# A change to a kernel

A Trainium2 kernel in raw Bass. Each change is traced through the code before it is run; then its result is given, and at the end why.

## The inputs

From the reference program:

~~~python
kernel_name = 'mk_prb_d2_jaxref_r8_2f1d19'
~~~

The reference program's inputs, by name, type and shape:

~~~text
L0_attn_x: float32 [8, 512, 128]
L0_attn_Wq: float32 [128, 128]
L0_attn_bq: float32 [128]
L0_attn_Wk: float32 [2, 128, 128]
L0_attn_bk: float32 [2, 128]
L0_attn_Wv: float32 [2, 128, 128]
L0_attn_bv: float32 [2, 128]
L0_attn_Wo: float32 [128, 128]
L0_attn_bo: float32 [128]
L0_attn_ln_g: float32 [128]
L0_attn_ln_b: float32 [128]
L0_ffn_router_w: float32 [8, 128]
L0_ffn_router_b: float32 [8]
L0_ffn_expert_w: float32 [8, 128, 128]
L0_ffn_expert_b: float32 [8, 128]
L1_attn_wq: float32 [128, 128]
L1_attn_wk: float32 [128, 128]
L1_attn_wv: float32 [128, 128]
L1_attn_wgq: float32 [128, 64]
L1_attn_wgk: float32 [128, 64]
L1_attn_wgv: float32 [128, 64]
L1_attn_r_out_w: float32 [64, 128]
L1_attn_gate_local_w: float32 [16, 8]
L1_attn_gate_remote_w: float32 [16, 8]
L1_attn_w_out: float32 [128, 128]
L1_ffn_gate_w: float32 [8, 128]
L1_ffn_w1: float32 [8, 128, 512]
L1_ffn_b1: float32 [8, 512]
L1_ffn_w2: float32 [8, 512, 128]
L1_ffn_b2: float32 [8, 128]
~~~

## The kernel

This version passes the check below. Parts that the changes do not touch are left out, as marked.

~~~python
from contextlib import ExitStack
import concourse.bass as bass
from concourse import mybir
F32 = mybir.dt.float32
BF16 = mybir.dt.bfloat16
I32 = mybir.dt.int32
ALU = mybir.AluOpType
ACT = mybir.ActivationFunctionType
AX = mybir.AxisListType.X
P = 128
EPS = 1e-5
NEG = -1e30
# ... lines 13 to 15 left out
        self.eng, self.sem, self.n = eng, sem, 0
# ... lines 17 to 28 left out
def build(nc, d, out, sorted0, sorted1, ydram):
    B, S, C = d["L0_attn_x"].shape
    E = d["L0_ffn_router_w"].shape[0]
    F = d["L1_ffn_w1"].shape[2]
# ... lines 33 to 35 left out
    T = S // P
    NT = B * T
    FC = F // P
    ROW = C + 2
    NT0 = sorted0.shape[0] // P
    NT1 = sorted1.shape[0] // P
    NT1U = NT1 - 1
# ... lines 43 to 54 left out
    with ctx:
        def sb(name, shape, dt=F32):
            return ctx.enter_context(nc.sbuf_tensor(name, shape, dt))
        def sem(name):
            return ctx.enter_context(nc.semaphore(name))
        x_all = sb("x_all", [P, NT, C])
        xr_all = sb("xr_all", [P, NT, ROW])
        xnT_all = sb("xnT_all", [C, B * (W + S)])
        w2 = sb("w2", [P, E * FC, C])
        b1T = sb("b1T", [P, E * FC])
# ... lines 65 to 71 stand in the diff
        lower = sb("lower", [P, P], BF16)
        block1 = sb("block1", [P, H])
# ... lines 74 to 90 left out
        ones_row = sb("ones_row", [1, P])[:, :]
        bv_bc = sb("bv_bc", [P, NK, C])
        rb_bc = sb("rb_bc", [P, E])
# ... lines 94 to 102 stand in the diff
        wgq = sb("wgq", [C, 2 * LAT])
        wgk = sb("wgk", [C, 2 * LAT])
        wgv = sb("wgv", [C, LAT])
        rout = sb("rout", [2 * LAT, 2, C])
        wout = sb("wout", [C, C])
# ... lines 108 to 126 left out
        kidx = sb("kidx", [P, NT1])
        cmp_ = sb("cmp_", [P, NT1 * E])
# ... lines 129 to 131 left out
        kexp = sb("kexp", [P, NT1])
        expert = sb("expert", [P, 2, NT1], I32)
# ... lines 134 to 139 left out
        SPACE = 20620
        arena = sb("arena", [P, SPACE + E * F])
        w1 = arena[:, SPACE:SPACE + E * F].rearrange("p (e f) -> p e f", e=E)
# ... lines 143 to 145 left out
        def view(n, parts=P, dt=F32):
            a = arena[0:parts, at[0]:at[0] + n]
            at[0] += n
            assert at[0] <= limit[0], at[0]
            return a if dt == F32 else a.bitcast(dt)
        psum = ctx.enter_context(nc.psum_tensor("psum", [P, 8, 512], F32))
# ... lines 152 to 154 left out
        s_w3 = sem("s_w3")
        s_const = sem("s_const")
        s_pool = sem("s_pool")
        s_pre = [sem(f"s_pre{n}") for n in range(2)]
        s_chain = sem("s_chain")
        s_achain = sem("s_achain")
# ... lines 161 to 166 stand in the diff
        s_xn = sem("s_xn")
        s_tp = sem("s_tp")
# ... lines 169 to 191 left out
        start_views()
        raw = view(6 * C).rearrange("p (n c) -> p n c", n=6)
# ... lines 194 to 202 stand in the diff
                eng.dma_start(dst, src).then_inc(sem_, 16)
        def x_loads(sp):
            for b in range(B):
                sp.dma_start(x_all[:, b * T:(b + 1) * T, :], x_v[:, b * T:(b + 1) * T, :]).then_inc(s_x[b], 16)
        def setup_loads(act):
            load_list(act, s_w, [
# ... lines 209 to 214 left out
                (raw_e, d["L0_ffn_expert_w"].rearrange("e o c -> o e c")),
                (raw_b, d["L1_ffn_b1"].rearrange("e (j f) -> (e j) f", f=P)),
# ... lines 217 to 227 stand in the diff
            load_list(sp, s_w2, [
                (glr[:, 0, :], d["L1_attn_gate_local_w"].rearrange("h e -> (h e)").partition_broadcast(P)),
                (glr[:, 1, :], d["L1_attn_gate_remote_w"].rearrange("h e -> (h e)").partition_broadcast(P)),
# ... lines 231 to 233 left out
                (wgq[:, 0:LAT], d["L1_attn_wgq"]),
                (wgk[:, 0:LAT], d["L1_attn_wgk"]),
# ... lines 236 to 255 stand in the diff
            ch.after(g.memset(onesb[:, :], 1.0))
            ch.after(g.memset(b3[:, :], 0.0))
            ch.after(g.memset(ones_row, 1.0))
            ch.after(g.memset(xnT_all[:, :].rearrange("p (b n) -> p b n", b=B)[:, :, 0:W], 0.0))
            ch.after(g.memset(pre_row, 0.0))
# ... lines 261 to 276 left out
            ch.after(g.iota(kidx[:, :], pattern=[[1, NT1]], base=0, channel_multiplier=0,
                            allow_small_or_imprecise_dtypes=True))
            ch.sync()
            def keep(view, pattern, base, mult, fill=0.0, op=ALU.is_ge):
                ch.link(g.affine_select(out=view, in_=view, compare_op=op, fill=fill, base=base, pattern=pattern,
                                        channel_multiplier=mult))
            keep(ident[:, :], [[-1, P]], 0, 1, 1.0, ALU.not_equal)
            ch.link(g.iota(pre_row[:, C + 1:C + 2].bitcast(I32), pattern=[[0, 1]], base=BAD_ROW,
# ... lines 285 to 301 left out
            ch.link(g.tensor_tensor(tmp, ident[:, 0:64], ident[:, 64:P], ALU.add))
            ch.link(g.tensor_tensor(tmp[:, 0:32], tmp[:, 0:32], tmp[:, 32:64], ALU.add))
            ch.link(g.tensor_tensor(tmp[:, 0:16], tmp[:, 0:16], tmp[:, 16:32], ALU.add))
# ... lines 305 to 310 stand in the diff
                pe.transpose(psum[:, 3, i * C:(i + 1) * C], raw[:, i, :], ident[:, :])
            pe.transpose(psum[:, 2, 0:C], raw[:, 4, :], ident[:, :])
            pe.transpose(psum[:, 4, C:2 * C], raw[:, 5, :], ident[:, :])
            for i in range(2):
                pe.transpose(psum[:, 4, 2 * C + i * E:2 * C + (i + 1) * E], raw_r[:, i, :], ident[0:E, 0:E])
            mm = pe.transpose(psum[:, 4, 3 * C:3 * C + E * FC], raw_b, ident[0:E * FC, 0:E * FC])
            mm.then_inc(s_tr, 1)
            for e in range(E):
                mm = pe.transpose(psum[:, 5 + e // 4, (e % 4) * C:(e % 4 + 1) * C], raw_e[:, e, :], ident[:, :])
            mm.then_inc(s_tr, 1)
        def setup_pe_bias(pe):
            pe.wait_ge(s_seta, 2)
            pe.wait_ge(s_setv, 4)
            pe.matmul(psum[0:1, 2, C:2 * C], lnb[:, :], woT[:, :], start=True, stop=False)
            pe.matmul(psum[0:1, 2, C:2 * C], ones_row[:, 0:1], bo_row[:, :], start=False, stop=True).then_inc(s_tr, 1)
        def setup_act(act):
            act.wait_ge(s_w, 16 * N_W)
# ... lines 328 to 334 left out
            act.activation(weT, psum[:, 5:7, :].rearrange("p a (b c) -> p (a b) c", c=C), ACT.Copy).then_inc(s_seta, 1)
        N_SETA = 5
        def setup_dve(v):
            v.wait_ge(s_tr, 1)
            v.tensor_tensor(wqT[:, :], psum[:, 3, 0:C], ident[:, :], ALU.add).then_inc(s_setv, 1)
            v.tensor_tensor(wkT.rearrange("p (k c) -> p k c", k=NK),
                            psum[:, 3, C:3 * C].rearrange("p (k c) -> p k c", k=NK),
                            ident[:, :].unsqueeze(1).to_broadcast([P, NK, C]), ALU.add).then_inc(s_setv, 1)
            v.tensor_tensor(wvT[:, 0, :], psum[:, 3, 3 * C:4 * C], ident[:, :], ALU.add).then_inc(s_setv, 1)
# ... lines 344 to 370 stand in the diff
            v.wait_ge(s_const, 3)
            ch.link(v.tensor_reduce(head_m[:, :], block1[:, :].rearrange("p (g h) -> p h g", g=G), AX, ALU.add))
            ch.after(v.tensor_scalar(head_m[:, :], head_m[:, :], SCORE, None, ALU.mult))
            ch.after(v.tensor_scalar(gk_m[:, :], block1[0:64, :], SCORE, None, ALU.mult))
            ch.after(v.tensor_scalar(wgk[:, 0:LAT], wgk[:, 0:LAT], NL / S, None, ALU.mult))
            ch.after(v.tensor_scalar(wgv[:, :], wgv[:, :], NL / S, None, ALU.mult))
            ch.after(v.tensor_scalar(wout[:, :], wout[:, :], 0.5, None, ALU.mult))
            ch.link(v.tensor_tensor(glr[:, :, :], glr[:, :, :], wq1[:, :].unsqueeze(1).to_broadcast([C, 2, C]),
                                    ALU.mult))
# ... lines 380 to 382 left out
            v.engine_nop().then_inc(s_l1, 1)
# ... lines 384 to 392 left out
        s_yl = [sem(f"s_yl{r}") for r in range(4)]
        s_yu = sem("s_yu")
        s_rn = sem("s_rn")
        NP2 = B // 2
        def flat(a, n):
            return a[:, n:n + 1, :].rearrange("p a c -> p (a c)")
        def variances(v, ch, i):
# ... lines 400 to 402 left out
            ch.after(v.tensor_tensor(rs, me, mo, ALU.subtract))
            ch.link(v.tensor_tensor(q, qe, qo, ALU.add))
            ch.link(v.tensor_tensor(rs, rs, rs, ALU.mult))
            ch.link(v.scalar_tensor_tensor(out=rs, in0=rs, scalar=C / 4.0, in1=q, op0=ALU.mult, op1=ALU.add))
            v.tensor_scalar(rs, rs, 1.0 / C, EPS, ALU.mult, ALU.add).then_inc(s_stat, 1)
        def inverses(v, ch, i):
            m, rs = (a[:, i * 2 * T:(i + 1) * 2 * T] for a in (mean, rstd))
            ch.link(v.reciprocal(rs, rs))
            ch.link(v.scalar_tensor_tensor(out=m, in0=m, scalar=-0.5, in1=rs, op0=ALU.mult, op1=ALU.mult))
# ... lines 412 to 460 left out
        def root(act, layer, i):
            rs = rstd[:, i * 2 * T:(i + 1) * 2 * T]
            act.wait_ge(s_stat, i + (NP2 * layer + 1))
# ... lines 464 to 476 left out
        def gather_pool(g, p):
            for b in (2 * p, 2 * p + 1):
                if p >= 2:
                    g.wait_ge(s_yu, 2 * (p - 1))
                for t in range(T):
                    g.indirect_dma_start(out=yl[b % 4][:, t, :], out_offset=None, in_=ydram[0:NT0 * P, :],
                                         in_offset=bass.IndirectOffsetOnAxis(ap=slot[:, 0, b * T + t:b * T + t + 1],
                                                                             axis=0),
                                         bounds_check=NT0 * P - 1, oob_is_err=False).then_inc(s_yl[b % 4], 16)
        def norm1_statistics(v, ch, i):
            for b in (2 * i, 2 * i + 1):
                v.wait_ge(s_yl[b % 4], 64 * (i // 2 + 1))
# ... lines 489 to 499 left out
        def norm1_inverses(v, ch, i):
            v.wait_ge(s_root, NP2 + i + 1)
            inverses(v, ch, i)
            v.engine_nop().then_inc(s_rn, 1)
# ... lines 504 to 519 left out
        def route_first(v, ch):
            ch.link(v.tensor_reduce(top[:, :], lg[:, :, :], AX, ALU.max))
            ch.link(v.tensor_tensor(ra[:, :, :], lg[:, :, :], bc_e(top[:, :]), ALU.subtract))
            v.engine_nop().then_inc(s_rt, 1)
# ... lines 524 to 529 left out
        def route_mask(v, ch, layer):
# ... lines 531 to 534 left out
            v.engine_nop().then_inc(s_rt, 1)
# ... lines 536 to 555 left out
        def route_slots(v, ch, layer):
            nt = NT1 if layer else NT0
            c3 = cmp_[:, 0:E * NT].rearrange("p (e t) -> p e t", e=E)
            ch.link(v.tensor_tensor(c3, cnt[:, :].unsqueeze(2).to_broadcast([P, E, NT]),
                                    big_t[:, :].unsqueeze(1).to_broadcast([P, E, NT]), ALU.is_gt))
# ... lines 561 to 569 left out
            ch.link(v.tensor_tensor(dst2[:, :], src2[:, :], cnt[:, :], ALU.subtract))
            ch.link(v.tensor_scalar(dst2[:, :], dst2[:, :], float(P), None, ALU.mult))
            ch.link(v.tensor_tensor(rd[:, :, :], rd[:, :, :], dst2[:, :].unsqueeze(1).to_broadcast([P, NT, E]),
                                    ALU.add))
            for c, m in ((0, m1), (1, m2))[:layer + 1]:
                ch.link(v.tensor_tensor(rc[:, :, :], rd[:, :, :], m[:, :, :], ALU.mult))
                ch.link(v.tensor_reduce(slotf[:, :], rc[:, :, :], AX, ALU.add))
                ch.link(v.tensor_copy(slot[:, c, :], slotf[:, :]))
            v.engine_nop().then_inc(s_slot, 1)
            c4 = cmp_[:, 0:nt * E].rearrange("p (k e) -> p k e", e=E)
            ch.link(v.tensor_tensor(c4, kidx[:, 0:nt].unsqueeze(2).to_broadcast([P, nt, E]),
                                    src2[:, :].unsqueeze(1).to_broadcast([P, nt, E]), ALU.is_ge))
            ch.link(v.tensor_reduce(kexp[:, 0:nt], c4, AX, ALU.add))
            ch.link(v.tensor_scalar(expert[:, layer, 0:nt], kexp[:, 0:nt], float(E - 1), None, ALU.min))
            v.engine_nop().then_inc(s_exp, 1)
        def routing0_dve(v):
# ... lines 586 to 593 left out
            v.engine_nop().then_inc(s_rt, 1)
# ... lines 595 to 599 left out
        def routing0_pe(pe):
            pe.wait_ge(s_rt, 2)
            m = mb[:, :, :].rearrange("p t e -> p (t e)")
            pe.matmul(psum[:, 6, 0:NT * E], lower[:, :], m, start=True, stop=True)
            pe.matmul(psum[:, 7, 0:NT * E], onesb[:, 0:P], m, start=True, stop=True).then_inc(s_rps, 1)
        def scatter_pool(g, layer, choice, dst):
            g.wait_ge(s_slot, layer + 1)
            g.wait_ge(s_xn, B * (layer + 1))
# ... lines 608 to 616 stand in the diff
        NKN = T * NK * H
        NQN = T * H
# ... lines 619 to 626 left out
        a_uq = [view(S) for _ in range(2)]
        a_tk = [view(2 * S) for _ in range(2)]
        a_sq = [view(S) for _ in range(2)]
# ... lines 630 to 632 left out
        a_kh = [view(2 * S).rearrange("p (t k c) -> p t k c", t=T, k=NK) for _ in range(2)]
# ... lines 634 to 639 left out
        g_y = [view(4 * C).rearrange("p (j c) -> p j c", j=4) for _ in range(2)]
        g_xT = [view(4 * P) for _ in range(2)]
        g_x = [view(4 * C).rearrange("p (j c) -> p j c", j=4) for _ in range(3)]
        a_o = [view(S).rearrange("p (t c) -> p t c", t=T) for _ in range(2)]
        yl = [view(T * C).rearrange("p (t c) -> p t c", t=T) for _ in range(4)]
# ... lines 645 to 648 left out
        (a_q, a_tqr, a_uqr, a_zqr, a_sqr, a_nsq, a_nsu, a_k, a_tkr, a_ukr, a_k2r, a_red, a_root, b_all) = (
            sem(n) for n in ("a_q a_tqr a_uqr a_zqr a_sqr a_nsq a_nsu a_k a_tkr a_ukr a_k2r a_red a_root "
# ... lines 651 to 672 left out
        def group_turn_pe(pe, k):
# ... lines 674 to 676 left out
            for j in range(4):
                mm = pe.transpose(psum[:, 1, j * P:(j + 1) * P], g_x[k % 3][:, j, :], ident[:, :])
            mm.then_inc(g_xTp, 1)
        def group_turn_act(act, k):
# ... lines 681 to 683 left out
            act.activation(g_xT[k % 2], psum[:, 1, :], ACT.Copy).then_inc(g_xTr, 1)
        def group_pe(pe, k):
            if k:
                pe.wait_ge(g_yr, k)
# ... lines 688 to 699 stand in the diff
            if k >= 2:
                act.wait_ge(g_st[k % 2], 16 * (k // 2))
            act.activation(g_y[k % 2].rearrange("p j c -> p (j c)"), psum[:, 3, :], ACT.Copy).then_inc(g_yr, 1)
        def feat_pe(pe, prev, cur):
            if cur:
                b, r = batch(cur), cur[0] % 2
                pe.wait_ge(a_uqr, b + 1)
                pe.matmul(psum[:, r, :], b3[:, 0:C], onesb[:, :], start=True, stop=False)
                pe.matmul(psum[:, r, :], wqT[:, :], xnT(b), start=False, stop=True).then_inc(a_q, 1)
                pe.wait_ge(a_ukr, b + 1)
                for t in range(T):
                    o = psum[:, 2 + 2 * r + t // 2, (t % 2) * 2 * C:(t % 2 + 1) * 2 * C]
# ... lines 712 to 721 stand in the diff
                for t in range(T):
                    mm = pe.matmul(psum[:, 6 + r, t * H:(t + 1) * H], a_sq[r][:, t * P:(t + 1) * P],
# ... lines 724 to 727 left out
        def feat_act(act, prev, cur):
            if cur:
                b, r = batch(cur), cur[0] % 2
                act.wait_ge(a_q, b + 1)
                act.wait_ge(a_zqr, b + 1)
                act.activation(a_uq[r], psum[:, r, :], ACT.Tanh, scale=0.5).then_inc(a_tqr, 1)
                act.wait_ge(a_k, b + 1)
                act.wait_ge(a_ukr, b + 1)
                act.activation(a_tk[r], keys_psum(r), ACT.Tanh, scale=0.5).then_inc(a_tkr, 1)
            if prev:
                b = batch(prev)
                act.wait_ge(a_ukr, b + 3)
                act.wait_ge(a_red, b + 1)
                act.activation(a_k2, a_uk[:, bass.ds(b * 2 * S, 2 * S)], ACT.Square, bias=1.0).then_inc(a_k2r, 1)
# ... lines 742 to 746 left out
        def feat_dve(v, prev, cur):
            if cur:
                b, r = batch(cur), cur[0] % 2
                v.wait_ge(a_tqr, b + 1)
                v.scalar_tensor_tensor(out=a_uq[r], in0=a_uq[r], scalar=1.0, in1=psum[:, r, :], op0=ALU.add,
                                       op1=ALU.mult).then_inc(a_uqr, 1)
                v.wait_ge(a_uqr, b + 3)
                v.tensor_scalar(a_zqs[:, bass.ds(b * S, S)], a_uq[r], 1.0, None, ALU.add).then_inc(a_zqr, 1)
                v.wait_ge(a_tkr, b + 1)
                v.scalar_tensor_tensor(out=a_uk[:, bass.ds(b * 2 * S, 2 * S)], in0=a_tk[r], scalar=1.0,
                                       in1=keys_psum(r), op0=ALU.add, op1=ALU.mult).then_inc(a_ukr, 1)
            if prev:
                b, r = batch(prev), prev[0] % 2
                v.wait_ge(a_k2r, b + 1)
                v.tensor_reduce(a_nn[:, bass.ds(b * NN, NKN)], a_k2.rearrange("p (n e) -> p n e", e=HD), AX,
                                ALU.add).then_inc(a_red, 1)
                v.wait_ge(a_nsq, b + 2)
                v.tensor_copy(a_nn[:, bass.ds(b * NN + NKN, NQN)], psum[:, 6 + r, 0:NQN]).then_inc(a_nsu, 1)
        def roots_act(act):
            act.wait_ge(a_red, 1 + B)
            act.wait_ge(a_nsu, 2 + B)
            act.activation(a_nn, a_nn, ACT.Sqrt).then_inc(a_root, 1)
        def roots_dve(v):
# ... lines 770 to 772 left out
            v.wait_ge(a_zqr, 2 + B)
            v.wait_ge(a_sqr, B)
            v.sem_inc(b_all, 1)
        def state_pe(pe, three, two, one, turn, work):
            if two:
                b, r = batch(two), two[0] % 2
                pe.wait_ge(b_gs, b + 1)
                for k in range(NK):
                    mm = pe.transpose(psum[:, 2, k * C:(k + 1) * C], a_G[:, k, 0:C], ident[:, :])
# ... lines 782 to 791 left out
            if three:
                b = batch(three)
                pe.wait_ge(b_on, b + 1)
                for t in range(T):
                    mm = pe.transpose(psum[:, 6, t * P:(t + 1) * P], a_on[:, t, :], ident[:, :])
# ... lines 797 to 808 left out
                group_turn_pe(pe, k)
            if three:
# ... lines 811 to 817 stand in the diff
                                   start=False, stop=(t == T - 1), skip_group_check=True)
                mm.then_inc(b_wo, 1)
            if one:
                b, r = batch(one), one[0] % 2
                pe.wait_ge(b_kh, b + 1)
                for k in range(NK):
                    for t in range(T):
                        mm = pe.matmul(psum[:, 0, k * NG:(k + 1) * NG], a_kh[r][:, t, k, :],
                                       xr_all[:, bass.ds(b * T + t, 1), 0:NG].rearrange("p a c -> p (a c)"),
# ... lines 827 to 860 left out
        def state_dve(v, three, two, one):
            ch = Chain(v, s_chain)
            if three:
                v.wait_ge(b_sq, batch(three) + 1)
                ch.link(v.reciprocal(a_rl[:, :], a_ve[:, :]))
                v.scalar_tensor_tensor(out=a_nb[:, :], in0=mv4[:, :, 0], scalar=-1.0, in1=a_rl[:, :], op0=ALU.mult,
                                       op1=ALU.mult).then_inc(b_rl, 1)
# ... lines 868 to 872 left out
            if two:
# ... lines 874 to 882 left out
                v.tensor_tensor(a_bd, a_s[:, 0, :], bmask[:, :, :].rearrange("p h e -> p (h e)"),
                                ALU.mult).then_inc(b_bd, 1)
# ... lines 885 to 887 left out
            if one:
                b, r = batch(one), one[0] % 2
                v.scalar_tensor_tensor(out=a_kh[r].rearrange("p t k (h e) -> p (t k h) e", e=HD),
                                       in0=a_uk[:, bass.ds(b * 2 * S, 2 * S)].rearrange("p (n e) -> p n e", e=HD),
                                       scalar=1.0, in1=a_kn[:, :].unsqueeze(2).to_broadcast([P, NKN, HD]),
                                       op0=ALU.add, op1=ALU.mult).then_inc(b_kh, 1)
# ... lines 894 to 954 left out
        def ffn_sp(sp):
            sv = sorted1.rearrange("(n p) c -> p n c", p=P)
            def step(k, i, r):
                t = tile(k, i, r, -2)
                if t:
# ... lines 960 to 964 left out
                    sp.dma_start(f_w1[rr % 4], w1[:, bass.ds(e, 1), :].rearrange("p a f -> p (a f)")).then_inc(
                        f_w[rr % 4], 16)
                t = tile(k, i, r, 0)
                if t:
# ... lines 969 to 974 left out
                    sp.dma_start(f_x[rr], sv[:, bass.ds(n, 1), :].rearrange("p a c -> p (a c)")).then_inc(
                        f_ld[rr], 16)
            steps(sp, 0, 2, step)
        def ffn_pe(pe):
            def step(k, i, r):
                t = tile(k, i, r, 1)
                if t:
                    n, u, rr = t
                    pe.wait_ge(f_ld[rr], (u + 1) * 16)
                    pe.transpose(psum[:, rr % 2, 0:P], f_x[rr][:, 0:C], ident[:, :]).then_inc(f_xTp, 1)
# ... lines 985 to 1044 left out
        def ffn_pool(g):
            def step(k, i, r):
                t = tile(k, i, r, 0)
                if t:
# ... lines 1049 to 1053 left out
                    g.indirect_dma_start(out=ydram, out_offset=bass.IndirectOffsetOnAxis(
# ... lines 1055 to 1061 left out
        c_kz = [view(G * XP).rearrange("p (h n) -> p h n", h=G) for _ in range(2)]
        c_gq = [view(S) for _ in range(2)]
        c_gk = [view(LH * NL).rearrange("p (n h) -> p n h", h=LH) for _ in range(2)]
        c_gv = [view(G * LH * (HD + 1)).rearrange("p (j h e) -> p j h e", j=G, h=LH) for _ in range(2)]
        c_lg = view(S)
        c_lsx = [view(512) for _ in range(2)]
        c_sx = [view(512) for _ in range(2)]
        c_p = [view(512) for _ in range(2)]
        c_pp = [view(512) for _ in range(2)]
        c_pc = [view(512) for _ in range(2)]
        c_lp = [view(512) for _ in range(2)]
        c_lpT = [view(512) for _ in range(2)]
# ... lines 1074 to 1076 left out
        c_t = [view(T * 2 * H).rearrange("p (a n) -> p a n", a=2) for _ in range(2)]
# ... lines 1078 to 1081 left out
        c_v = [view((NB + 1) * G * HE).rearrange("p (n g h e) -> p n g h e", n=NB + 1, g=G, h=G) for _ in range(2)]
        c_q = [mix0[:, k * S:(k + 1) * S] for k in range(2)]
        c_xp8 = wkv[:, :]
        c_cb, c_cbT = mix0[:, 2 * S:3 * S], mix0[:, 3 * S:4 * S]
# ... lines 1086 to 1091 left out
        def ring_uses():
            seq = list(first)
            for b in range(B):
                for half, names in enumerate((even, odd)):
                    for n in names:
                        owner = b + (n[0] == "+") - (n[0] == "-")
                        if 0 <= owner < B:
                            seq.append((n.lstrip("+-"), owner))
                    seq += behind.get((b, half), [])
            seq += [(n, B - 1) for n in ("remT", "remo", "cbT", "out")]
            return {use: k for k, use in enumerate(seq)}
# ... lines 1103 to 1108 stand in the diff
            k = uses_of[name, b]
            return psum[:, 4 + k % 4, :], r_rdy[k % 4], r_free[k % 4], k // 4 + 1
# ... lines 1111 to 1114 left out
        def emptied(eng, name, b):
            _, _, free, n = slot_of(name, b)
            eng.wait_ge(free, n)
        def attn1_init(g, r):
            ch = Chain(g, s_pool)
            g.sem_clear(s_pool)
# ... lines 1121 to 1134 left out
            ch.after(g.tensor_copy(c_v[r].rearrange("p n g h e -> p (n g) h e")[:, :, :, HD],
                                   quad[:, :].unsqueeze(1).to_broadcast([P, (NB + 1) * G, G])))
            ch.link(g.tensor_copy(c_gv[r][:, :, :, HD:HD + 1],
                                  gm[:, :].unsqueeze(1).unsqueeze(3).to_broadcast([P, G, LH, 1])))
            g.engine_nop().then_inc(c_init, 1)
        def attn1_pe(pe):
# ... lines 1141 to 1145 left out
            def rows_turned(b):
                pe.wait_ge(s_xn, B + b + 1)
                o, rdy = begin("xT", b)
                for t in range(T):
                    mm = pe.transpose(o[:, t * P:(t + 1) * P], xr_all[:, b * T + t, 0:C], ident[:, :])
                mm.then_inc(rdy, 1)
            def logits(i):
                emptied(pe, "xT", 2 * i + 1)
                o, rdy = begin("lg", i)
                for t in range(2 * T):
                    mm = pe.matmul(o[:, t * E:(t + 1) * E], xnT(2 * i + t // T, t % T * P, (t % T + 1) * P),
                                   rwT[:, 1, :], start=True, stop=True, skip_group_check=True)
# ... lines 1158 to 1162 left out
            def routing1():
# ... lines 1164 to 1167 left out
                pe.matmul(o[:, NT * E:2 * NT * E], onesb[:, 0:P], m, start=True, stop=True).then_inc(rdy, 1)
            def project(name, b):
# ... lines 1170 to 1180 left out
                elif name == "G":
                    for n in range(NB):
                        k, t = n % G, n // G
                        og = o[W * k:W * k + W, 0:T * 2 * H].rearrange("p (a t h) -> p a t h", a=2, t=T)
                        mm = pe.matmul(og[:, :, t, :], xnT(b, n * W, (n + 1) * W),
                                       wg16[:, :, :].rearrange("p a h -> p (a h)"), start=True, stop=True,
                                       skip_group_check=True)
                elif name == "GX":
# ... lines 1189 to 1192 left out
                    mm = pe.matmul(o[:, G * LAT:G * LAT + NL], wgk[:, :], c_xp, start=True, stop=True,
                                   skip_group_check=True)
# ... lines 1195 to 1198 left out
            def scores(u):
# ... lines 1200 to 1204 left out
                if u:
                    pe.wait_ge(c_sxr, 2 * u)
                for tt in range(2):
                    for k in range(G):
# ... lines 1209 to 1214 left out
                        if n == 0:
                            for g in range(G):
                                row = slice(W * g, W * g + W)
                                o = psum[0:W, g, 0:256].rearrange("p (h c m) -> p h c m", h=G, c=2)
                                mm = pe.matmul(o[:, :, 0, :], eye32[row, :], negs[row, :], start=False, stop=True,
                                               skip_group_check=True)
# ... lines 1221 to 1334 left out
        def attn1_act(act):
# ... lines 1336 to 1370 left out
            def pooled_rows(b):
                if b < B:
                    act.wait_ge(c_xpr, 2 * b + 1)
                    act.activation(c_xp8.rearrange("p (n h) -> p n h", h=LH),
                                   c_xp.unsqueeze(2).to_broadcast([C, NL, LH]), ACT.Copy).then_inc(c_xpr, 1)
# ... lines 1376 to 1379 left out
            def probs(b, t):
# ... lines 1381 to 1383 left out
                act.wait_ge(c_sxr, j + 1)
# ... lines 1385 to 1461 left out
                    logits(2)
# ... lines 1463 to 1468 stand in the diff
                    v.tensor_reduce(c_xp, xnT(b).rearrange("p (n e) -> p n e", n=NL), AX, ALU.add).then_inc(c_xpr, 1)
            def latent_operands(b):
                if b < B:
                    o, free = filled(v, "GX", b)
                    v.tensor_tensor(c_gk[b % 2][0:LAT, :, :],
                                    o[0:LAT, G * LAT:G * LAT + NL].unsqueeze(2).to_broadcast([LAT, NL, LH]),
                                    gk_m[:, 0:LH].unsqueeze(1).to_broadcast([LAT, NL, LH]), ALU.mult)
                    v.tensor_tensor(c_gv[b % 2][:, :, :, 0:HD],
                                    o[:, 0:G * LAT].rearrange("p (j h e) -> p j h e", j=G, h=LH),
                                    gm[:, :].unsqueeze(1).unsqueeze(3).to_broadcast([P, G, LH, HD]),
                                    ALU.mult).then_inc(free, 1)
            def window_softmax(u):
# ... lines 1481 to 1483 left out
                for tt in range(2):
# ... lines 1485 to 1487 left out
                    ch.link(v.copy_predicated(cur, later[:, :].bitcast(I32).unsqueeze(1).unsqueeze(1)
                                              .to_broadcast([P, G, G, W]), sv[:, :, :, 0, :]))
# ... lines 1490 to 1492 left out
                        v.wait_ge(c_pr, j - 1)
# ... lines 1494 to 1499 stand in the diff
                sv = o[:, 0:n * LH].rearrange("p (n h) -> p n h", h=LH)
# ... lines 1501 to 1504 left out
                v.tensor_tensor(c_lsx[t % 2][:, 0:n * LH].rearrange("p (n h) -> p n h", h=LH), sv,
                                c_lmx.unsqueeze(1).to_broadcast([P, n, LH]), ALU.subtract).then_inc(free, 1)
                v.wait_ge(free, slot_of(f"L{t}", b)[3])
            def split(b, t):
                o, free = filled(v, f"T{t}", b)
                ov = o.rearrange("p (g q) -> p g q", g=G)
                for part, m in ((c_pp, m_prev), (c_pc, m_cur)):
                    ins = v.tensor_tensor(part[t % 2].rearrange("p (g q) -> p g q", g=G), ov,
                                          m[:, :, :].rearrange("p k q -> p (k q)").unsqueeze(1).to_broadcast([P, G, P]),
                                          ALU.mult)
                ins.then_inc(free, 1)
            def normalise(b, s):
# ... lines 1517 to 1523 left out
                ch.link(v.scalar_tensor_tensor(out=c_rs, in0=gl, scalar=1.0, in1=c_rs,
                                               op0=ALU.add, op1=ALU.mult))
                v.tensor_tensor(c_lg[:, 2 * s * C:2 * (s + 1) * C].rearrange("p (n e) -> p n e", e=HD), ov[:, :, 0:HD],
                                c_rs.unsqueeze(2).to_broadcast([P, 2 * H, HD]), ALU.mult)
                v.tensor_tensor(c_rem[:, 2 * s * LAT:2 * (s + 1) * LAT].rearrange("p (n e) -> p n e", e=HD),
                                lv[:, :, 0:HD], c_lrs.unsqueeze(2).to_broadcast([P, 2 * LH, HD]),
                                ALU.mult).then_inc(free, 1)
                v.wait_ge(free, slot_of(f"O{s}", b)[3])
            def joined(b):
# ... lines 1533 to 1535 left out
                v.scalar_tensor_tensor(out=c_cb.rearrange("p (n e) -> p n e", e=HD),
                                       in0=c_t[b % 2][:, 1, :].unsqueeze(2).to_broadcast([P, T * H, HD]), scalar=1.0,
                                       in1=o.rearrange("p (n e) -> p n e", e=HD), op0=ALU.add,
                                       op1=ALU.mult).then_inc(free, 1)
# ... lines 1540 to 1549 left out
            latent_operands(0)
            window_softmax(0)
# ... lines 1552 to 1560 stand in the diff
                    norm1_statistics(v, ch, 3)
                if b == 2:
# ... lines 1563 to 1567 left out
                if b == 0:
                    norm1_inverses(v, ch, 1)
# ... lines 1570 to 1580 stand in the diff
                if b == 1:
                    for i in range(NP2):
# ... lines 1583 to 1590 left out
                    route_mask(v, ch, 1)
                normalise(b, 1)
# ... lines 1593 to 1598 stand in the diff
        s_ids = sem("s_ids")
        def ids1(g):
# ... lines 1601 to 1606 left out
        z_y = [view(2 * S).rearrange("p (k t c) -> p k t c", k=2, t=T) for _ in range(Z)]
# ... lines 1608 to 1625 left out
        def last_act(act):
            with act.Fori(0, B // Z) as i:
                for r in range(Z):
                    b = i * Z + r
                    act.wait_ge(z_ld[r], (i + 1) * 32)
                    for t in range(T):
                        ins = act.activation(z_y[r][:, 0, t, :], z_y[r][:, 0, t, :], ACT.Copy,
                                             scale=gate[:, 0, bass.ds(b * T + t, 1)])
                    ins.then_inc(z_s, 1)
        def last_dve(v):
            ch = Chain(v, s_chain)
            with v.Fori(0, B // Z) as i:
                for r in range(Z):
                    b = i * Z + r
                    v.wait_ge(z_ld[r], (i + 1) * 32)
                    for t in range(T):
                        n = b * T + t
                        xt = x_all[:, bass.ds(n, 1), :].rearrange("p a c -> p (a c)")
                        ch.after(v.scalar_tensor_tensor(out=xt, in0=z_y[r][:, 1, t, :],
                                                        scalar=gate[:, 1, bass.ds(n, 1)], in1=xt,
                                                        op0=ALU.mult, op1=ALU.add))
# ... lines 1647 to 1649 left out
                    xb = x_all[:, bass.ds(b * T, T), :]
# ... lines 1651 to 1654 left out
        def _(sp):
            x_loads(sp)
            late_loads(sp)
            groups_sp(sp)
            expert_loads(sp)
# ... lines 1660 to 1666 stand in the diff
        def _(g):
            setup_pool(g)
# ... lines 1669 to 1678 left out
            scatter_pool(g, 1, 0, sorted1)
            ids1(g)
            scatter_pool(g, 1, 1, sorted1)
            ffn_pool(g)
        @block.scalar
        def _(act):
# ... lines 1685 to 1700 left out
        def _(v):
            for s, n in [(a_uqr, 2), (a_zqr, 2), (a_ukr, 2),
                         (a_nsu, 2), (a_nsq, 1), (a_red, 1), (b_xu, 1)]:
# ... lines 1704 to 1712 left out
            norm1_statistics(v, ch, 0)
            norm1_inverses(v, ch, 0)
# ... lines 1715 to 1721 stand in the diff
        def _(pe):
# ... lines 1723 to 1725 left out
            setup_pe_bias(pe)
# ... lines 1727 to 1743 stand in the diff
        "L0_ffn_expert_w", "L0_ffn_expert_b", "L1_attn_wq", "L1_attn_wk", "L1_attn_wv", "L1_attn_wgq",
        "L1_attn_wgk", "L1_attn_wgv", "L1_attn_r_out_w", "L1_attn_gate_local_w", "L1_attn_gate_remote_w",
        "L1_attn_w_out", "L1_ffn_gate_w", "L1_ffn_w1", "L1_ffn_b1", "L1_ffn_w2", "L1_ffn_b2"]
def kernel(**inputs):
# ... lines 1748 to 1761 left out
    sorted1 = nc.dram_tensor("sorted1", (2 * rows + experts * P, shape[2] + 2), F32, kind="Internal").ap()
    ydram = nc.dram_tensor("ydram", (2 * rows, shape[2]), F32, kind="Internal").ap()
    build(nc, d, out, sorted0, sorted1, ydram)
    r = run_bass_kernel_spmd(nc, [arrays], core_ids=[0])
    return r.results[0]["out_0_dram"]
~~~

## The check

Each version is built for the chip and then run in the instruction-level simulator with its race detector on. The run must end, and the outputs must be finite and agree with the reference within bounds. A version can fail by a data race, a semaphore race, a deadlock, NaN or inf, wrong values, a read of memory that it has not written, or a refusal by the build. The simulator fills memory that was never written with NaN and refuses most reads of bytes that still belong to an earlier tile.

## Change 1, to the kernel above

~~~diff
--- before.py
+++ after.py
@@ -65,7 +65,6 @@
         b2_bc = sb("b2_bc", [P, E, C])
         mix0 = sb("mix0", [P, 2 * E * C])
         weT = mix0[:, 0:E * C].rearrange("p (e c) -> p e c", e=E)
-        eb_row = mix0[0:1, E * C:2 * E * C]
         pre_row = sb("pre_row", [P, ROW])[:, :]
         ident = sb("ident", [P, P])
         onesb = sb("onesb", [P, 512], BF16)
@@ -94,9 +93,14 @@
         lng = sb("lng", [C, 1])
         lnb = sb("lnb", [C, 1])
         bo_row = sb("bo_row", [1, C])
-        bo_all = sb("bo_all", [1, C])
-        bparts = sb("bparts", [3, 3, 3 * C], BF16)
-        b3 = sb("b3", [P, 3 * C], BF16)
+        spare = mix0[0:1, E * C:2 * E * C]
+        bo_all, bo_res = spare[:, 0:C], spare[:, C:2 * C]
+        bo_parts = spare[:, 2 * C:4 * C].bitcast(BF16).rearrange("o (k c) -> o k c", c=C)
+        BJ = 16
+        BP = (3 + E) * C // BJ
+        bias_all = sb("bias_all", [BP, 2, BJ])
+        bias_parts = sb("bias_parts", [BP, 3, BJ], BF16)
+        b3 = sb("b3", [P, (4 + E) * C], BF16)
         wq1 = sb("wq1", [C, C])
         wk1 = sb("wk1", [C, C])
         wv1 = sb("wv1", [C, C])
@@ -161,6 +165,7 @@
         s_tr = sem("s_tr")
         s_trc = sem("s_trc")
         s_bp = sem("s_bp")
+        s_b3 = sem("s_b3")
         s_setv = sem("s_setv")
         s_seta = sem("s_seta")
         s_phase = sem("s_phase")
@@ -194,9 +199,7 @@
         raw_e = view(E * C).rearrange("p (n c) -> p n c", n=E)
         raw_r = view(2 * C, parts=E).rearrange("p (n c) -> p n c", n=2)
         raw_b = view(P, parts=E * FC)
-        brow = view(3 * C, parts=3)
-        bres = view(3 * C, parts=3)
-        N_W = 15
+        N_W = 16
         GM_TMP = at[0]
         def load_list(eng, sem_, pairs):
             for dst, src in pairs:
@@ -217,11 +220,12 @@
                 (lng[:, :], d["L0_attn_ln_g"].rearrange("(c o) -> c o", o=1)),
                 (lnb[:, :], d["L0_attn_ln_b"].rearrange("(c o) -> c o", o=1)),
                 (bo_row[:, :], d["L0_attn_bo"].rearrange("(o c) -> o c", o=1)),
-                (brow[:, 0:C], d["L0_attn_bq"].partition_broadcast(3)),
-                (brow[:, C:3 * C], d["L0_attn_bk"].rearrange("k c -> (k c)").partition_broadcast(3)),
+                (bias_all[0:C // BJ, 0, :], d["L0_attn_bq"].rearrange("(p j) -> p j", j=BJ)),
+                (bias_all[C // BJ:3 * C // BJ, 0, :], d["L0_attn_bk"].rearrange("k (p j) -> (k p) j", j=BJ)),
+                (bias_all[3 * C // BJ:BP, 0, :], d["L0_ffn_expert_b"].rearrange("e (p j) -> (e p) j", j=BJ)),
                 (bv_bc[:, :, :], d["L0_attn_bv"].partition_broadcast(P)),
                 (rb_bc[:, :], d["L0_ffn_router_b"].partition_broadcast(P))])
-        N_W2 = 12
+        N_W2 = 11
         def late_loads(sp):
             sp.wait_ge(s_const, 2)
             sp.dma_start(s0_v, pre_row[:, 0:C].unsqueeze(1).to_broadcast([P, NT0, C])).then_inc(s_pre[0], 16)
@@ -236,20 +240,26 @@
                 (wgv[:, :], d["L1_attn_wgv"]),
                 (rout[0:LAT, 0, :], d["L1_attn_r_out_w"]),
                 (rout[LAT:2 * LAT, 1, :], d["L1_attn_r_out_w"]),
-                (wout[:, :], d["L1_attn_w_out"]),
-                (eb_row, d["L0_ffn_expert_b"].rearrange("(o e) c -> o (e c)", o=1))])
-        def expert_loads(sp):
-            for p in range(NP2):
-                for r in range(2):
-                    sp.wait_ge(s_yl[2 * (p % 2) + r], 64 * (p // 2 + 1))
-            v = sorted1.rearrange("(n p) c -> p n c", p=P)
-            sp.dma_start(v, pre_row.unsqueeze(1).to_broadcast([P, NT1, ROW])).then_inc(s_pre[1], 16)
+                (wout[:, :], d["L1_attn_w_out"])])
+            sp.wait_ge(s_bp, 5)
+            for k in range(3):
+                sp.dma_start(b3[k:k + 1, 0:(3 + E) * C].rearrange("o (p j) -> o p j", j=BJ),
+                             bias_parts[:, k, :]).then_inc(s_b3, 16)
             load_list(sp, s_w3, [
                 (w2[:, :, :], d["L1_ffn_w2"].rearrange("e (j f) h -> f (e j) h", f=P)),
                 (b2_bc[:, :, :], d["L1_ffn_b2"].partition_broadcast(P))])
+            v = sorted1.rearrange("(n p) c -> p n c", p=P)
+            sp.dma_start(v, pre_row.unsqueeze(1).to_broadcast([P, NT1, ROW])).then_inc(s_pre[1], 16)
+            sp.wait_ge(s_bp, 10)
+            for k in range(3):
+                sp.dma_start(b3[k:k + 1, (3 + E) * C:(4 + E) * C], bo_parts[:, k, :]).then_inc(s_b3, 16)
+        def expert_loads(sp):
             sp.wait_ge(s_yu, 2 * NP2)
             sp.wait_ge(s_phase, 3)
-            sp.dma_start(w1, d["L1_ffn_w1"].rearrange("e h f -> h e f")).then_inc(s_w3, 16)
+            for e in range(E):
+                sp.wait_ge(c_sxr, 12 + 6 * e)
+                sp.dma_start(w1[:, e, :], d["L1_ffn_w1"][e]).then_inc(s_w3, 16)
+        N_W3 = 2 + E
         def setup_pool(g):
             ch = Chain(g, s_pool)
             ch.after(g.memset(ident[:, :], 0.0))
@@ -305,6 +315,9 @@
             ch.link(g.tensor_tensor(gm[:, :], tmp[:, 0:8], tmp[:, 8:16], ALU.add))
             g.engine_nop().then_inc(s_const, 1)
         def setup_pe(pe):
+            pe.wait_ge(s_pool, 2)
+            for _ in range(28):
+                pe.matmul(psum[:, 0, :], onesb[:, 0:P], onesb[:, :], start=True, stop=True)
             pe.wait_ge(s_const, 2)
             pe.wait_ge(s_w, 16 * N_W)
             for i in range(4):
@@ -344,27 +357,24 @@
             v.tensor_tensor(wvT[:, 1, :], psum[:, 2, 0:C], ident[:, :], ALU.add).then_inc(s_setv, 1)
         def setup_dve_bias(v):
             v.wait_ge(s_tr, 3)
-            v.tensor_copy(bo_all[:, :], psum[0:1, 2, C:2 * C]).then_inc(s_setv, 1)
+            v.tensor_copy(bo_all, psum[0:1, 2, C:2 * C]).then_inc(s_setv, 1)
         N_SETV = 5
         def biases_pool(g):
             g.wait_ge(s_w, 16 * N_W)
-            g.tensor_copy(bparts[:, 0, :], brow).then_inc(s_bp, 1)
-            g.wait_ge(s_bp, 1)
-            g.tensor_tensor(bres, brow, bparts[:, 0, :], ALU.subtract).then_inc(s_bp, 1)
-            g.wait_ge(s_bp, 2)
-            g.tensor_copy(bparts[:, 1, :], bres).then_inc(s_bp, 1)
-            g.wait_ge(s_bp, 3)
-            g.tensor_tensor(bres, bres, bparts[:, 1, :], ALU.subtract).then_inc(s_bp, 1)
-            g.wait_ge(s_bp, 4)
-            g.tensor_copy(bparts[:, 2, :], bres).then_inc(s_bp, 1)
-            g.wait_ge(s_bp, 5)
-            for k in range(3):
-                g.tensor_scalar(bparts[:, k, :], bparts[:, k, :], ident[0:3, k:k + 1], None, ALU.mult).then_inc(s_bp, 1)
-            g.wait_ge(s_bp, 8)
-            g.tensor_tensor(bparts[:, 0, :], bparts[:, 0, :], bparts[:, 1, :], ALU.add).then_inc(s_bp, 1)
-            g.wait_ge(s_bp, 9)
-            g.tensor_tensor(b3[0:3, :], bparts[:, 0, :], bparts[:, 2, :], ALU.add).then_inc(s_bp, 1)
-        N_BP = 10
+            split_pool(g, bias_all[:, 0, :], bias_all[:, 1, :], bias_parts, 0)
+            g.wait_ge(s_setv, N_SETV)
+            split_pool(g, bo_all, bo_res, bo_parts, 5)
+        def split_pool(g, whole, rest, parts, n):
+            g.tensor_copy(parts[:, 0, :], whole).then_inc(s_bp, 1)
+            g.wait_ge(s_bp, n + 1)
+            g.tensor_tensor(rest, whole, parts[:, 0, :], ALU.subtract).then_inc(s_bp, 1)
+            g.wait_ge(s_bp, n + 2)
+            g.tensor_copy(parts[:, 1, :], rest).then_inc(s_bp, 1)
+            g.wait_ge(s_bp, n + 3)
+            g.tensor_tensor(rest, rest, parts[:, 1, :], ALU.subtract).then_inc(s_bp, 1)
+            g.wait_ge(s_bp, n + 4)
+            g.tensor_copy(parts[:, 2, :], rest).then_inc(s_bp, 1)
+            g.wait_ge(s_bp, n + 5)
         def layer1_dve(v):
             ch = Chain(v, s_chain)
             v.wait_ge(s_w2, 16 * N_W2)
@@ -608,9 +618,16 @@
             g.wait_ge(s_pre[layer], 16)
             for t in range(NT):
                 if layer:
-                    g.wait_ge(c_sxr, 12 + (choice * NT + t) * 20 // (2 * NT))
-                else:
-                    g.wait_ge(a_zqr, 2 + t // 3 if t < 3 * B else 2 + B)
+                    g.wait_ge(c_pace, 42 + choice * NT + t)
+                elif t >= 3 * B:
+                    g.wait_ge(a_zqr, 2 + B)
+                elif t >= 3:
+                    if t % 3 == 0:
+                        g.wait_ge(a_zqr, 2 + t // 3)
+                    elif t % 3 == 1:
+                        g.wait_ge(a_ukr, 2 + t // 3)
+                    else:
+                        g.wait_ge(a_nsu, 1 + t // 3)
                 g.indirect_dma_start(out=dst, out_offset=bass.IndirectOffsetOnAxis(ap=slot[:, choice, t:t + 1], axis=0),
                                      in_=xr_all[:, t, :] if layer else xr_all[:, t, 0:C], in_offset=None, bounds_check=dst.shape[0] - 1,
                                      oob_is_err=False).then_inc(s_sc, 16)
@@ -688,12 +705,16 @@
             else:
                 pe.wait_ge(s_exp, 1)
             pe.wait_ge(g_xTr, k + 1)
+            chosen = []
             for j in range(4):
                 e = pe.value_load(expert[0:1, 0, 4 * k + j:4 * k + j + 1], min_val=0, max_val=E - 1)
-                o = psum[:, 3, j * C:(j + 1) * C]
-                pe.matmul(o, ones_row, eb_row[:, bass.ds(e * C, C)], start=True, stop=False)
-                mm = pe.matmul(o, g_xT[k % 2][:, j * P:(j + 1) * P],
-                               weT[:, bass.ds(e, 1), :].rearrange("p a c -> p (a c)"), start=False, stop=True)
+                pe.matmul(psum[:, 3, j * C:(j + 1) * C], onesb[:, 0:P], b3[:, bass.ds(e * C + 3 * C, C)],
+                          start=(j == 0), stop=False, skip_group_check=True)
+                chosen.append(e)
+            for j, e in enumerate(chosen):
+                mm = pe.matmul(psum[:, 3, j * C:(j + 1) * C], g_xT[k % 2][:, j * P:(j + 1) * P],
+                               weT[:, bass.ds(e, 1), :].rearrange("p a c -> p (a c)"), start=False, stop=True,
+                               skip_group_check=True)
             mm.then_inc(g_yp, 1)
         def group_act(act, k):
             act.wait_ge(g_yp, k + 1)
@@ -712,10 +733,11 @@
                     pe.matmul(o, onesb[:, 0:P], b3[:, C:3 * C], start=True, stop=False)
                     mm = pe.matmul(o, xnT(b, t * P, (t + 1) * P), wkT, start=False, stop=True)
                 mm.then_inc(a_k, 1)
+                if b == 0:
+                    routing0_pe(pe)
             if prev:
                 b, r = batch(prev), prev[0] % 2
                 if b == 0:
-                    routing0_pe(pe)
                     pe.wait_ge(s_rt, 3)
                 pe.wait_ge(a_sqr, b + 1)
                 pe.wait_ge(a_nsu, b + 1)
@@ -811,7 +833,8 @@
                 b = batch(three)
                 pe.wait_ge(b_oTs, b + 1)
                 pe.wait_ge(b_xu, b + 1)
-                pe.matmul(psum[:, 7, :], ones_row, bo_all[:, :].unsqueeze(1).to_broadcast([1, T, C]),
+                pe.matmul(psum[:, 7, :], onesb[:, 0:P],
+                          b3[:, (3 + E) * C:(4 + E) * C].unsqueeze(1).to_broadcast([P, T, C]),
                           start=True, stop=False, skip_group_check=True)
                 for t in range(T):
                     mm = pe.matmul(psum[:, 7, t * C:(t + 1) * C], a_oT[:, t * P:(t + 1) * P], wog[:, :],
@@ -1103,6 +1126,7 @@
         uses_of = ring_uses()
         r_rdy = [sem(f"r_rdy{n}") for n in range(4)]
         r_free = [sem(f"r_free{n}") for n in range(4)]
+        c_pace = sem("c_pace")
         (c_init, c_xpr, c_sr, c_sxr, c_pr, c_lpr, c_cbr) = (
             sem(n) for n in "c_init c_xpr c_sr c_sxr c_pr c_lpr c_cbr".split())
         def slot_of(name, b):
@@ -1463,6 +1487,8 @@
             remote("remT", B - 1)
             remote("cbT", B - 1)
         def attn1_dve(v, ch):
+            def pace():
+                v.engine_nop().then_inc(c_pace, 1)
             def pooled(b):
                 if b < B:
                     emptied(v, "xT", b)
@@ -1494,6 +1520,7 @@
                     v.tensor_tensor(c_sx[tt].rearrange("p (g h m) -> p g h m", g=G, h=G), cur,
                                     mx.unsqueeze(3).to_broadcast([P, G, G, W]), ALU.subtract).then_inc(c_sxr, 1)
                     v.wait_ge(c_sxr, j + 1)
+                    pace()
             def latent_softmax(b, t):
                 o, free = filled(v, f"L{t}", b)
                 n = (t + 1) * 16
@@ -1552,9 +1579,13 @@
             for b in range(B):
                 latent_softmax(b, 0)
                 latent_softmax(b, 1)
+                pace()
                 split(b, 0)
+                pace()
                 split(b, 1)
+                pace()
                 joined(b - 1)
+                pace()
                 if b == 0:
                     norm1_statistics(v, ch, 1)
                 if b == 1:
@@ -1570,11 +1601,15 @@
                 if b == 1:
                     norm1_inverses(v, ch, 3)
                 normalise(b, 0)
+                pace()
                 pooled(b + 1)
                 latent_softmax(b, 2)
                 latent_softmax(b, 3)
+                pace()
                 split(b, 2)
+                pace()
                 split(b, 3)
+                pace()
                 if b == 0:
                     norm1_statistics(v, ch, 2)
                     v.wait_ge(c_init, 2)
@@ -1593,6 +1628,8 @@
                 if b == 2:
                     route_slots(v, ch, 1)
                 onto_stream(b - 1)
+                pace()
+                pace()
             joined(B - 1)
             onto_stream(B - 1)
             ch.restart()
@@ -1660,7 +1697,7 @@
             sp.wait_ge(s_phase, 6)
             sp.wait_ge(s_sc, 16 * NT * 3)
             sp.wait_ge(s_exp, 2)
-            sp.wait_ge(s_w3, 48)
+            sp.wait_ge(s_w3, 16 * N_W3)
             ffn_sp(sp)
             last_sp(sp)
         @block.gpsimd
@@ -1715,7 +1752,7 @@
             v.wait_ge(s_phase, 3)
             attn1_dve(v, ch)
             phase_end(v, 2)
-            v.wait_ge(s_w3, 48)
+            v.wait_ge(s_w3, 16 * N_W3)
             ffn_dve(v)
             last_dve(v)
         @block.tensor
@@ -1727,17 +1764,18 @@
             pe.wait_ge(s_const, 3)
             pe.wait_ge(s_seta, N_SETA)
             pe.wait_ge(s_setv, N_SETV)
-            pe.wait_ge(s_bp, N_BP)
+            pe.wait_ge(s_b3, 48)
             pe.wait_ge(s_xT, B)
             two_deep(pe, feat_pe)
             pe.wait_ge(s_w2, 16 * N_W2)
+            pe.wait_ge(s_b3, 96)
             states(pe, state_pe, TURNS, WORKS)
             phase_done(pe)
             pe.wait_ge(s_phase, 3)
             pe.wait_ge(s_l1, 1)
             attn1_pe(pe)
             phase_end(pe, 2)
-            pe.wait_ge(s_w3, 48)
+            pe.wait_ge(s_w3, 16 * N_W3)
             ffn_pe(pe)
 _INS = ["L0_attn_x", "L0_attn_Wq", "L0_attn_bq", "L0_attn_Wk", "L0_attn_bk", "L0_attn_Wv", "L0_attn_bv",
         "L0_attn_Wo", "L0_attn_bo", "L0_attn_ln_g", "L0_attn_ln_b", "L0_ffn_router_w", "L0_ffn_router_b",
~~~

### Trace

1. Hunks in order.
- `eb_row` goes. Its bytes, `mix0[0:1, E*C:2*E*C]`, become `spare` holding `bo_all`, `bo_res` and `bo_parts`. New: `bias_all`, `bias_parts`, and a wider `b3`.
- New semaphore `s_b3`. `N_W` goes 15 to 16 and `N_W2` goes 12 to 11.
- SP: three DMAs fill `b3` after `s_bp` 5, and three more after `s_bp` 10. The `sorted1` prefill moves earlier. `w1` becomes E DMAs, each behind `c_sxr`.
- PE: 28 warm-up matmuls into bank 0. Biases come through `onesb`/`b3`. `routing0_pe` moves into `cur`.
- Pool: `split_pool`, and new scatter waits on `c_pace`, `a_ukr`, `a_nsu`.
- DVE: `pace()` increments. Waits on `s_w3` become `16 * N_W3`.

2. Sizes. `wqT` is `psum[:, 3, 0:C]` plus `ident[:, :]`, and `ident` is `[P, P]`, so C = 128. `weT` has E rows of C and is copied from `psum[:, 5:7, :]` with `c=C`, which is 2*512/128 = 8 rows, so E = 8. `norm1_statistics` waits 64 on `s_yl` for one batch of T gathers at 16 each, so T = 4 and S = 512. As a second check, `c_cbT = mix0[:, 3*S:4*S]` needs 2*E*C >= 2048, which again gives E >= 8. `norm1_statistics` runs for i = 0..3, so NP2 = 4, B = 8 and NT = 32.

3. New buffers. `spare` has 1024 words. `bo_parts` takes words 256..511, bitcast to 512 bf16, so k = 4 rows of 128, of which 0..2 are used. `BP` = 11*128/16 = 88 partitions. `bias_all` rows are 0..7, 8..23 and 24..87, all loaded, and the list trades two entries for three, so `N_W` 16 matches. `s_w2` loses the `eb_row` entry, so 11 matches.

4. Is `b3` zero outside rows 0..2 before use? `g.memset(b3[:, :], 0.0)` precedes `ch.sync()` on Pool, and SP reaches `b3` only after `s_bp` 5, which Pool issues later. Columns 0..1407 come from the first trio and 1408..1535 from the second. The expert bias at `e * C + 3 * C` ends at 1408 for e = 7. Contents are good.

5. Does `split_pool` order its own steps? Each step waits `n + 1` through `n + 5` on `s_bp`. The second call starts at 5 after waiting `s_setv` for `bo_all`. These are cross-step waits, with no PSUM operand on Pool. Nothing open here.

6. Can `pe.wait_ge(s_b3, 48)` be met by the wrong DMAs? SP issues trio one, then the `w2`, `b2_bc` and `sorted1` DMAs, waits `s_bp` 10, then issues trio two on the same semaphore. `s_bp` 10 depends on `s_setv`, not on `s_b3`. The Trainium skill (DMA page) states that completion is not FIFO per issuing engine and that two DMAs in flight sharing one semaphore can meet an early threshold. No printed line makes trio two wait for trio one. By that page a late DMA of trio one can be covered by trio two's increments. This is a possible fault; in practice trio one has a long head start. It stays open.

7. Group PSUM. In `group_pe` bank 3 gets `start=(j == 0)`. The first matmul clears the bank's bits, and j = 1..3 write their own columns with clear bits, so they overwrite; the weight matmuls then add. The Trainium skill (PSUM page) gives exactly that idiom for disjoint columns. The previous layout used a start for each j, with each sum finished before the next start, so the change is sound.

8. Warm-up matmuls: `s_pool` 2 is the second link of the Pool chain, after `ident` and `onesb` are set. Bank 0 is not written by another engine before PE's own later `start=True`. No reader appears among the printed lines.

9. `routing0_pe` in `cur` for b == 0 writes banks 6 and 7. At that trip `prev` is empty, so bank `6 + r` is not yet used by the norm matmuls, and `pe.wait_ge(s_rt, 3)` still guards the first `prev`. That order holds.

10. Layer-0 scatter waits: t < 24 gives at most `a_zqr` 9, `a_ukr` 9 and `a_nsu` 8. Primes of 2 plus 8 increments give 10. All are reachable.

11. `c_sxr` total. `window_softmax` increments it once per `tt`, then `v.wait_ge(c_sxr, j + 1)` with a running j. One tile is 128 queries and `c_sx[tt]` is G*G*W = 512 wide, one tile's scores. `probs(b, t)` also waits `c_sxr, j + 1`, one per (b, t), and `split` runs for t = 0..3. So j runs over B*T = 32 tiles and the semaphore ends at 32. The removed wait `12 + ... * 20 // (2 * NT)` peaked at 12 + 63*20//64 = 31, which fits.

12. Is `c_pace` enough? The loop over b has ten direct `pace()` calls: 80. The 32 `tt` steps add 32, so 112. The largest wait is 42 + 32 + 31 = 105. Reached. This also agrees with two `window_softmax` calls per batch.

13. Now `expert_loads`: `for e in range(E): sp.wait_ge(c_sxr, 12 + 6 * e)`. The values are 12, 18, 24, 30, 36, 42, 48, 54. With a total of 32, e = 3 passes at 30 and e = 4 waits for 36. Could anything raise `c_sxr` later? Its only printed increment is in `window_softmax`. The printed waits in `window_softmax` and `probs` track j + 1 exactly, so a hidden extra increment would upset those.

14. Consequence. SP stays at e = 4. `s_w3` gets 2 + 4 DMAs, 96, while PE, DVE and SP wait for `16 * N_W3` = 160. The second FFN never begins, and `ffn_sp` is never reached.

15. Weighing. The `s_b3` sharing of step 6 is a possible race early in the run. The wait for 36 on a semaphore that stops at 32 is met on every schedule and cannot be passed. The forecast is a hang in the SP stream, with the semaphore race as the alternative.

Verdict before the run: it deadlocks (chance of passing: 5 in 100).

### Result

The version failed with a semaphore race.

~~~text
SemaphoreRace: SP (I-81) increments semaphore 120:s_b3 from 48 to 64 and is not ordered after PE (I-6378)'s wait for it >= 48, which can be met by SP (I-74) (incremented it to 16), SP (I-75) (incremented it to 32), SP (I-76) (incremented it to 48) and also by SP (I-75) (incremented it to 32), SP (I-76) (incremented it to 48) and this update: on hardware the wait may pass after either.
~~~

## Trying a fix

Step 6 found it: I-74 to I-76 are trio one, I-81 starts trio two on `s_b3`, racing I-6378's wait for 48. SP must wait for 48 before trio two. Steps 13 and 14 show the same patch must bring `c_sxr` thresholds within 32, hence `2 * e`.

~~~diff
--- before.py
+++ after.py
@@ -252,4 +252,5 @@
             sp.dma_start(v, pre_row.unsqueeze(1).to_broadcast([P, NT1, ROW])).then_inc(s_pre[1], 16)
             sp.wait_ge(s_bp, 10)
+            sp.wait_ge(s_b3, 48)
             for k in range(3):
                 sp.dma_start(b3[k:k + 1, (3 + E) * C:(4 + E) * C], bo_parts[:, k, :]).then_inc(s_b3, 16)
@@ -258,5 +259,5 @@
             sp.wait_ge(s_phase, 3)
             for e in range(E):
-                sp.wait_ge(c_sxr, 12 + 6 * e)
+                sp.wait_ge(c_sxr, 12 + 2 * e)
                 sp.dma_start(w1[:, e, :], d["L1_ffn_w1"][e]).then_inc(s_w3, 16)
         N_W3 = 2 + E
~~~

Trio two is issued only after all 48 counts of trio one, so its increments follow those the PE wait counted. Trio one needs only `s_bp` 5, so the added wait closes no cycle. The eight `w1` waits become 12 to 26, under the 32 that `c_sxr` reaches, and `s_w3` can reach 160. Remaining risk lies in the order of the `c_pace` increments and in left-out lines; a pass is more likely than not. Chance of passing: 76 in 100.

The patched version passed the check.

The run confirms that the reported race is gone and that nothing else stops the patched program; the patched version was not run on a chip. The patch cures the fault. It gives up any overlap of the two trios, and the `w1` loads stand 2 counts of `c_sxr` apart, not 6. No run tested that second edit alone, and the total of 32 rests partly on calls in left-out lines, so the hang is not proven. A second semaphore for trio two would mend the race too.

## Why change 1 failed

A wait for at least a count is safe from a later increment that can fill the place of one it counted only when that increment is ordered after the wait, or after the increments that the wait counted. The message states the race. The Trainium skill's DMA page gives the hardware side: completion is not FIFO per issuing engine, and DMAs in flight that share a semaphore can fill each other's counts. On a chip, PE could then read a `b3` row before its bias parts land.

Before the change no DMA wrote `b3`. Pool built it in SBUF, and PE waited for `N_BP`, the last of Pool's ten steps.

The trace in hindsight. Step 6 found the reported pair but called it "a possible fault" because of a "long head start", and step 15 ranked it below the hang. The checker objects to the missing order, and step 6's own premise that nothing orders the trios was enough. PE's wait stands before `two_deep(pe, feat_pe)`, far ahead of the `w1` loads, so this fault is met first.

Steps 13 and 14 named a hang. The failing version stopped before it could show. The patched version, whose thresholds peak at 12 + 14 = 26, passes, which fits that arithmetic but does not prove it.

To carry over. When one semaphore counts two batches of DMAs and a wait stands at the first batch's total, look for an order that puts the second batch's increments after that wait, or after the completion of the first batch; a head start is not an order.
